# Attention phase: cost-driven interleaving of the unit schedule replaced by fixed position tables, with a regrouped pipeline fill

A Trainium2 kernel in raw Bass, reviewed for correctness before it was run.

## The reference

~~~python
import numpy as np
import jax
import jax.numpy as jnp
def _softmax(x, axis=-1):
    return jax.nn.softmax(x, axis=axis)
def _gelu(x):
    return jax.nn.gelu(x, approximate=True)
def _silu(x):
    return jax.nn.silu(x)
def _sigmoid(x):
    return jax.nn.sigmoid(x)
def _layernorm(x, axis=-1, eps=1e-05):
    m = jnp.mean(x, axis=axis, keepdims=True)
    v = jnp.var(x, axis=axis, keepdims=True)
    return (x - m) / jnp.sqrt(v + eps)
def _scatter_add(tgt, idx, src, axis=0):
    return tgt.at[idx].add(src)
def _segment_sum(src, seg, n):
    return jax.ops.segment_sum(src, seg, n)
kernel_name = 'mk_recurrent_d1_jaxref_r4_8e75fa'
def setup_inputs(seed: int=0):
    np.random.seed(seed)
    _w = jnp.asarray
    def _L0_attn_setup():
        import jax, jax.numpy as jnp
        import numpy as np
        from math import log, sqrt
        B, S, D, H = (2, 512, 256, 16)
        HD = D // H
        NUM_BUCKETS = 32
        MAX_DISTANCE = 128
        ROPE_BASE = 10000.0
        def _rope_cos_sin(seq_len, dim, base):
            inv_freq = 1.0 / base ** (jnp.arange(0, dim, 2, dtype=jnp.float32) / dim)
            t = jnp.arange(seq_len, dtype=jnp.float32)
            freqs = jnp.outer(t, inv_freq)
            emb = jnp.concatenate([freqs, freqs], axis=-1)
            return (jnp.cos(emb), jnp.sin(emb))
        def _rotate_half(t):
            d = t.shape[-1] // 2
            return jnp.concatenate([-t[..., d:], t[..., :d]], axis=-1)
        def _rel_pos_bucket(relative_position, num_buckets, max_distance):
            rp = -jnp.minimum(relative_position, 0)
            max_exact = num_buckets // 2
            is_small = rp < max_exact
            rp_f = jnp.maximum(rp.astype(jnp.float32), 1.0)
            large = max_exact + (jnp.log(rp_f / max_exact) / log(max_distance / max_exact) * (num_buckets - max_exact)).astype(jnp.int32)
            large = jnp.minimum(large, num_buckets - 1)
            return jnp.where(is_small, rp, large)
        key = jax.random.key(seed)
        kx, kq, kk, kv, ko, kr = jax.random.split(key, 6)
        scale = 0.02
        return {'x': jax.random.normal(kx, (B, S, D), dtype=jnp.float32), 'Wq': jax.random.normal(kq, (D, D), dtype=jnp.float32) * scale, 'Wk': jax.random.normal(kk, (D, D), dtype=jnp.float32) * scale, 'Wv': jax.random.normal(kv, (D, D), dtype=jnp.float32) * scale, 'Wo': jax.random.normal(ko, (D, D), dtype=jnp.float32) * scale, 'rel_emb': jax.random.normal(kr, (NUM_BUCKETS, H), dtype=jnp.float32) * scale}
    _L0_attn_in = _L0_attn_setup()
    def _L0_ffn_setup():
        import jax, jax.numpy as jnp
        import numpy as np
        E = 8
        H = 256
        F = 256
        K = 2
        B, T = (2, 256)
        key = jax.random.key(seed)
        k1, k2, k3, k4 = jax.random.split(key, 4)
        return {'hidden_states': jax.random.normal(k1, (B, T, H), dtype=jnp.float32), 'router_weight': jax.random.normal(k2, (E, H), dtype=jnp.float32), 'gate_up_proj': jax.random.normal(k3, (E, 2 * F, H), dtype=jnp.float32), 'down_proj': jax.random.normal(k4, (E, H, F), dtype=jnp.float32)}
    _L0_ffn_in = _L0_ffn_setup()
    _d = {'L0_attn_x': _L0_attn_in['x'], 'L0_attn_Wq': _L0_attn_in['Wq'], 'L0_attn_Wk': _L0_attn_in['Wk'], 'L0_attn_Wv': _L0_attn_in['Wv'], 'L0_attn_Wo': _L0_attn_in['Wo'], 'L0_attn_rel_emb': _L0_attn_in['rel_emb'], 'L0_ffn_router_weight': _L0_ffn_in['router_weight'], 'L0_ffn_gate_up_proj': _L0_ffn_in['gate_up_proj'], 'L0_ffn_down_proj': _L0_ffn_in['down_proj']}
    _x0 = _d['L0_attn_x']
    _d['L0_attn_x'] = jax.random.normal(jax.random.fold_in(jax.random.key(seed), 1), (8, 1024, 256), dtype=_x0.dtype)
    del _x0
    return _d
def reference(L0_attn_x, L0_attn_Wq, L0_attn_Wk, L0_attn_Wv, L0_attn_Wo, L0_attn_rel_emb, L0_ffn_router_weight, L0_ffn_gate_up_proj, L0_ffn_down_proj):
    def _L0_attn_ref(x, Wq, Wk, Wv, Wo, rel_emb):
        import jax, jax.numpy as jnp
        import numpy as np
        from math import log, sqrt
        B, S, D, H = (2, 512, 256, 16)
        HD = D // H
        NUM_BUCKETS = 32
        MAX_DISTANCE = 128
        ROPE_BASE = 10000.0
        def _rope_cos_sin(seq_len, dim, base):
            inv_freq = 1.0 / base ** (jnp.arange(0, dim, 2, dtype=jnp.float32) / dim)
            t = jnp.arange(seq_len, dtype=jnp.float32)
            freqs = jnp.outer(t, inv_freq)
            emb = jnp.concatenate([freqs, freqs], axis=-1)
            return (jnp.cos(emb), jnp.sin(emb))
        def _rotate_half(t):
            d = t.shape[-1] // 2
            return jnp.concatenate([-t[..., d:], t[..., :d]], axis=-1)
        def _rel_pos_bucket(relative_position, num_buckets, max_distance):
            rp = -jnp.minimum(relative_position, 0)
            max_exact = num_buckets // 2
            is_small = rp < max_exact
            rp_f = jnp.maximum(rp.astype(jnp.float32), 1.0)
            large = max_exact + (jnp.log(rp_f / max_exact) / log(max_distance / max_exact) * (num_buckets - max_exact)).astype(jnp.int32)
            large = jnp.minimum(large, num_buckets - 1)
            return jnp.where(is_small, rp, large)
        b, s, d = x.shape
        def heads_split(t):
            return t.reshape(b, s, H, HD).transpose(0, 2, 1, 3)
        q = heads_split(x @ Wq)
        k = heads_split(x @ Wk)
        v = heads_split(x @ Wv)
        cos, sin = _rope_cos_sin(s, HD, ROPE_BASE)
        q = q * cos + _rotate_half(q) * sin
        k = k * cos + _rotate_half(k) * sin
        pos = jnp.arange(s, dtype=jnp.int32)
        rel = pos[None, :] - pos[:, None]
        buckets = _rel_pos_bucket(rel, NUM_BUCKETS, MAX_DISTANCE)
        bias = rel_emb[buckets].transpose(2, 0, 1)[None]
        scores = jnp.einsum('bhqd,bhkd->bhqk', q, k) / sqrt(HD) + bias
        causal = jnp.tril(jnp.ones((s, s), dtype=bool))
        scores = jnp.where(causal, scores, jnp.float32(-1000000000.0))
        attn = jax.nn.softmax(scores, axis=-1)
        ctx = jnp.einsum('bhqk,bhkd->bhqd', attn, v)
        ctx = ctx.transpose(0, 2, 1, 3).reshape(b, s, d)
        return ctx @ Wo
    def _L0_ffn_ref(hidden_states, router_weight, gate_up_proj, down_proj):
        import jax, jax.numpy as jnp
        import numpy as np
        E = 8
        H = 256
        F = 256
        K = 2
        B, T = (2, 256)
        b, t, h_dim = hidden_states.shape
        h = hidden_states.reshape(-1, h_dim)
        logits = h @ router_weight.T
        probs = jax.nn.softmax(logits, axis=-1)
        top_v, top_i = jax.lax.top_k(probs, K)
        top_v = top_v / top_v.sum(axis=-1, keepdims=True)
        combine = (jax.nn.one_hot(top_i, E, dtype=top_v.dtype) * top_v[..., None]).sum(axis=1)
        combine = combine.T
        def body(acc, xs):
            gu, dp, w = xs
            gate, up = jnp.split(h @ gu.T, 2, axis=-1)
            out = jax.nn.silu(gate) * up @ dp.T
            return (acc + w[:, None] * out, None)
        acc0 = jnp.zeros_like(h)
        final, _ = jax.lax.scan(body, acc0, (gate_up_proj, down_proj, combine))
        return final.reshape(b, t, h_dim)
    x = L0_attn_x
    xn = _layernorm(x, axis=-1)
    s = _L0_attn_ref(xn, L0_attn_Wq, L0_attn_Wk, L0_attn_Wv, L0_attn_Wo, L0_attn_rel_emb)
    g = _silu(_L0_ffn_ref(xn, L0_ffn_router_weight, L0_ffn_gate_up_proj, L0_ffn_down_proj))
    x = x + s * g
    return x
_drawn_inputs = setup_inputs
def setup_inputs(seed=0):
    import zlib
    import numpy as np
    out = dict(_drawn_inputs(seed))
    spreads = {}
    factors = {'L0_attn_rel_emb': 3.414}
    for name, (base, spread) in spreads.items():
        noise = np.random.default_rng([zlib.crc32(name.encode()), seed]).standard_normal(out[name].shape)
        drawn = base * np.exp(spread * noise) if base else spread * noise
        out[name] = jnp.asarray(drawn.astype(out[name].dtype))
    for name, factor in factors.items():
        out[name] = (out[name] * factor).astype(out[name].dtype)
    return out
~~~

## The kernel before

This version passed the check below.

Parts that the change does not touch are left out, as marked.

~~~python
from contextlib import ExitStack
import concourse.bass as bass
from concourse import mybir
F32 = mybir.dt.float32
BF16 = mybir.dt.bfloat16
I32 = mybir.dt.int32
U32 = mybir.dt.uint32
ALU = mybir.AluOpType
ACT = mybir.ActivationFunctionType
AX = mybir.AxisListType
P = 128
B, S, D = 8, 1024, 256
H, HD = 16, 16
G = 4
NG = H // G
T = S // P
NT = B * T
KD = D // P
E, F = 8, 256
NU = B * NG
EPS = 1e-5
BIG = 1.0e30
LOWEST = -3.0e38
NBUCKET = 32
NREL = 2 * P + P
QCAP = B * S
NX = 2 * B * S // P + E
DUMMY = E * QCAP
NROW = DUMMY + E * P
QTERM = (0, 0, 0, 1, 1, 2)
KTERM = (0, 1, 2, 0, 1, 0)
NTERM = len(QTERM)
KROWS = NTERM * HD
MROWS = 3
def phase_a(nc, x, cst, xs, xT_dram, slots_dram, dl_dram, fvec_dram, frow_dram, tab, unused):
    with ExitStack() as ctx:
        def sb(name, shape, dt=F32):
            return ctx.enter_context(nc.sbuf_tensor("a_" + name, shape, dt))
        def sem(name):
            return ctx.enter_context(nc.semaphore("a_" + name))
        ps = ctx.enter_context(nc.psum_tensor("a_ps", [P, 8, 512], F32))
# ... lines 42 to 117 left out
        CST = 16 * 7
# ... lines 119 to 160 left out
        def _(pool):
            nc.gpsimd.memset(zero[:], 0.0).then_inc(zero_ready, 1)
            nc.gpsimd.iota(pcol[:], [[0, 1]], channel_multiplier=1,
                           allow_small_or_imprecise_dtypes=True).then_inc(iota_ready, 1)
            nc.gpsimd.iota(tnum[:], [[1, NX]], channel_multiplier=0,
                           allow_small_or_imprecise_dtypes=True).then_inc(iota_ready, 1)
            def scatter(blk, j):
                pool.wait_ge(xn_ready, blk * T + T)
# ... lines 169 to 206 left out
        def _(v):
            n = [0]
            V = nc.vector
# ... lines 210 to 222 left out
            def block_(i, j):
# ... lines 224 to 275 left out
                seq(V.tensor_copy(acum[:, 0, :], acum[:, T, :]))
                if not isinstance(i, int):
                    v.wait_ge(slot_stored[j], i * 32)
                for c in range(2):
# ... lines 280 to 286 left out
            start = 4
            per = first - start
            with v.Fori(1, B // 2) as i:
                n[0] = 0
                base[0] = i * per + start
                for j in range(2):
                    block_(i, j)
            assert n[0] == per
            n[0] = 0
            base[0] = start + per * (B // 2)
            v.wait_ge(cnt_psum, 1)
            v.wait_ge(iota_ready, 2)
# ... lines 299 to 325 left out
        def _(pe):
            M = nc.tensor
            pe.wait_ge(cst_loaded, CST)
            pe.wait_ge(dve, 4)
            M.matmul(ps[0:H, 4, 0:NREL], rel[:], fone[:, 0, :], start=True, stop=True)
            M.matmul(ps[0:H, 5, 0:NREL], rel[:], fone[:, 1, :], start=True, stop=True).then_inc(f_psum, 1)
            def block_(i, j):
                blk = i * 2 + j
                past = not isinstance(blk, int) or blk >= 1
                for c in range(4):
                    pe.wait_ge(xn_ready, blk * T + 2 * c + 2)
                    if past or c >= 2:
                        pe.wait_ge(xT_ready, blk * 4 + c - 1)
                    for k in range(KD):
# ... lines 340 to 355 left out
                M.matmul(ps[:, 3, 0:T * E], lower[:], both[:].rearrange("p t e -> p (t e)"),
                         start=True, stop=False)
                M.matmul(ps[:, 3, 0:T * E], ones[:], acum[:, 0:T, :].rearrange("p t e -> p (t e)"),
                         start=False, stop=True).then_inc(pos_psum, 1)
            for j in range(2):
                block_(0, j)
# ... lines 362 to 364 left out
            pe.wait_ge(pos_read, B)
            M.matmul(ps[:, 3, 0:E], ones[:], acum[:, T, :], start=True, stop=True).then_inc(cnt_psum, 1)
def phase_b(nc, cst, xs, ys, tab):
    U = 4
    with ExitStack() as ctx:
        def sb(name, shape, dt=F32):
            return ctx.enter_context(nc.sbuf_tensor("b_" + name, shape, dt))
        def sem(name):
            return ctx.enter_context(nc.semaphore("b_" + name))
        ps = ctx.enter_context(nc.psum_tensor("b_ps", [P, 8, 512], F32))
# ... lines 375 to 397 left out
        y_stored = [sem(f"y_stored{n}") for n in range(2)]
        def fixed(t):
            return isinstance(t, int)
        def loop(eng, body):
# ... lines 402 to 410 left out
        def _(sp):
# ... lines 412 to 414 left out
            def body(i, j):
                t = i * U + j
                if not fixed(t) or t >= U:
                    sp.wait_ge(xT_psum, t - U + 1)
                row = nc.sync.value_load(tab[0:1, 0, bass.ds(t, 1)], min_val=0, max_val=NROW - P)
# ... lines 420 to 431 left out
        def _(pe):
            M = nc.tensor
            pe.wait_ge(w_loaded, 48)
            def transpose_x(i, jj):
                t, j = i * U + jj, jj % U
                pe.wait_ge(x_loaded[j], (i + jj // U) * 16 + 16)
                if not fixed(t) or t >= 2:
                    pe.wait_ge(xT_ready, t - 1)
                for k in range(KD):
                    ins = M.transpose(xt_ps[:, j % 2, k * P:(k + 1) * P], xt[:, j, k * P:(k + 1) * P], ident[:])
                ins.then_inc(xT_psum, 1)
            def gate_up(t, j, e):
                pe.wait_ge(xT_ready, t + 1)
                if not fixed(t) or t >= 2:
                    pe.wait_ge(h_ready, t - 1)
                for k in range(KD):
# ... lines 448 to 451 left out
            def transpose_h(t, j):
                pe.wait_ge(h_ready, t + 1)
                if not fixed(t) or t >= 2:
                    pe.wait_ge(hT_ready, t - 1)
                for k in range(KD):
                    ins = M.transpose(ht_ps[:, j % 2, k * P:(k + 1) * P], h[:, j % 2, k * P:(k + 1) * P], ident[:])
                ins.then_inc(hT_psum, 1)
            def down(t, j, e):
                pe.wait_ge(hT_ready, t + 1)
                if not fixed(t) or t >= 2:
                    pe.wait_ge(y_ready, t - 1)
                for k in range(KD):
# ... lines 464 to 469 left out
            def body(i, j):
                t = i * U + j
                if not fixed(t) or t < NX - 1:
                    transpose_x(i, j + 1)
                gate_up(t, j, expert(t))
                if not fixed(t) or t >= 1:
                    transpose_h(t - 1, (j - 1) % U)
                if not fixed(t) or t >= 2:
                    down(t - 2, (j - 2) % U, expert(t - 2))
            transpose_x(0, 0)
# ... lines 480 to 484 left out
        def _(act):
            def copy_x(t, j):
                act.wait_ge(xT_psum, t + 1)
                if not fixed(t) or t >= 2:
                    act.wait_ge(gu_psum, t - 1)
                nc.scalar.copy(xT[:, j % 2].rearrange("p k s -> p (k s)"),
                               xt_ps[:, j % 2, 0:D]).then_inc(xT_ready, 1)
            def tanh(t, j):
                act.wait_ge(gu_psum, t + 1)
                if not fixed(t) or t >= 2:
                    act.wait_ge(ga_ready, t - 1)
                nc.scalar.activation(th[:, j % 2, :], gu_ps[:, j % 2, 0:F], ACT.Tanh,
                                     scale=0.5).then_inc(th_ready, 1)
            def copy_h(t, j):
                act.wait_ge(hT_psum, t + 1)
                if not fixed(t) or t >= 2:
                    act.wait_ge(y_psum, t - 1)
                nc.scalar.copy(hT[:, j % 2].rearrange("p k s -> p (k s)"),
                               ht_ps[:, j % 2, 0:F]).then_inc(hT_ready, 1)
            def body(i, j):
                t = i * U + j
                if not fixed(t) or t < NX - 1:
                    copy_x(t + 1, (j + 1) % U)
                tanh(t, j)
                if not fixed(t) or t >= 1:
                    copy_h(t - 1, (j - 1) % U)
            copy_x(0, 0)
# ... lines 512 to 514 left out
        def _(v):
            V = nc.vector
            def swiglu(t, j):
# ... lines 518 to 520 left out
                v.wait_ge(ga_ready, t + 1)
                if not fixed(t) or t >= 2:
                    v.wait_ge(hT_psum, t - 1)
                V.tensor_tensor(h[:, j % 2, :], gu_ps[:, j % 2, F:2 * F], ga[:, j % 2, :],
                                ALU.mult).then_inc(h_ready, 1)
            def copy_y(i, jj):
                t, j = i * U + jj, jj % U
                v.wait_ge(y_psum, t + 1)
                if not fixed(t) or t >= 2:
                    v.wait_ge(y_stored[j % 2], (i * (U // 2) + jj // 2) * 16)
                V.tensor_copy(y[:, j % 2, :], y_ps[:, j % 2, 0:D]).then_inc(y_ready, 1)
            def body(i, j):
                t = i * U + j
                swiglu(t, j)
                if not fixed(t) or t >= 2:
                    copy_y(i, j - 2)
            loop(v, body)
            copy_y(NX // U, -2)
            copy_y(NX // U, -1)
def phase_c(nc, cst, xT_dram, frow_dram, part_dram, ctx_dram):
    with ExitStack() as ctx:
        def sb(name, shape, dt=F32):
            return ctx.enter_context(nc.sbuf_tensor("c_" + name, shape, dt))
        def sem(name):
            return ctx.enter_context(nc.semaphore("c_" + name))
        ps = ctx.enter_context(nc.psum_tensor("c_ps", [P, 8, 512], F32))
        NS = 3
        st_ps = [ps[:, n, :] for n in range(NS)]
        o_ps = ps[:, 3:5].rearrange("p b n -> p (b n)")
        NR = 3
        ring = [ps[:, 5 + n, :] for n in range(NR)]
        PS = 2 * G
        ident = sb("ident", [P, P])
# ... lines 554 to 592 left out
        p2_ready = sem("p2_ready")
        part_stored = sem("part_stored")
        stack_loaded = [sem(f"stack_loaded{n}") for n in range(2)]
        max_done = sem("max_done")
        mx_ready = sem("mx_ready")
        mr_ready = sem("mr_ready")
        m_ready = sem("m_ready")
        m_loaded = sem("m_loaded")
        st_full = sem("st_full")
        biased = sem("biased")
        exped = sem("exped")
        pv_done = sem("pv_done")
        oT_ready = sem("oT_ready")
        o_ready = sem("o_ready")
        rs_ready = sem("rs_ready")
        cn_ready = sem("cn_ready")
        cn_stored = [sem(f"cn_stored{n}") for n in range(2)]
        NW = 4
        NSTACK = 6
        def max_items():
            out = []
            for qt in range(T):
                last = (qt + 1) * P
                near = min(last, 512)
                per = 512 // near
                for h0 in range(0, G, per):
                    out.append(("near", qt, h0, per, last - near, near))
                far = last - near
                if far:
                    per = 512 // far if far <= 256 else 1
                    for h0 in range(0, G, per):
                        out.append(("far", qt, h0, per, 0, far))
            return out
        MAXI = max_items()
        NMAX = len(MAXI)
        PROJ = [("proj", p) for p in range(T // 2)]
        QKT = [("qkT", c) for c in range(2)]
        PIECES = [(kt, h, c, min(S - kt * P, c + 512))
                  for kt in range(T) for h in range(G) for c in range(0, S - kt * P, 512)]
        NP = len(PIECES)
        UPTO = [sum(1 for p in PIECES if p[0] <= kt) for kt in range(T)]
        assert NP % NS == 0
        PV = [(kt, max(kt * P, c), c + 512) for kt in range(T) for c in (0, 512) if kt * P < c + 512]
        NPV = len(PV)
        PV_UPTO = [sum(1 for p in PV if p[0] <= kt) for kt in range(T)]
        def cost(it):
            if it[0] == "proj":
                return 1280, 0
            if it[0] == "qkT":
                return 450, 0
            if it[0] == "mT":
                return 100, 500
            kind, qt, h0, per, k0, keys = it
            wn = min(2 * P, keys)
            far = 90 + per * (keys - wn) if keys > wn else 0
            return 216, per * (70 + wn) + far if kind == "near" else 90 + per * keys
        LEAD = 7
        QKT_AT, PROJ_AT = 10, 20
        START = -3
        def plan(u):
            fixed = isinstance(u, int)
            maxi = [] if fixed and not -1 <= u < NU - 1 else list(MAXI)
            qkt = [] if fixed and not -2 <= u < NU - 2 else list(QKT)
            proj = [] if fixed and not -3 <= u < NU - 3 else list(PROJ)
            mT = [("mT",)] if maxi else []
            out = []
            if fixed and u < 0:
                return ([("ring", it) for it in qkt] + [("p1", c) for _, c in qkt]
                        + [("ring", it) for it in maxi[:8] + proj + maxi[8:] + mT])
            spent = [0, 0]
            own = []
            for kt in range(T):
                for h in range(G):
                    own += [("piece", q, p) for q, p in enumerate(PIECES) if p[:2] == (kt, h)]
                    if kt and h in (1, 2):
                        own += [("pv", *p) for p in [p for p in PV if p[0] == kt - 1][h - 1:h]]
            def own_cost(st):
                if st[0] == "pv":
                    return 1.67 * (st[3] - st[2]) + 20, 0
                kt, h, c, e = st[2]
                return 0.42 * (e - c), 0 if c else 70 + min(2 * P, e)
            total = [sum(own_cost(st)[e] for st in own)
                     + sum(cost(it)[e] for it in maxi + qkt + proj + mT) for e in range(2)]
            def spend(c):
                for e in range(2):
                    spent[e] += c[e] / max(total[e], 1)
            def emit(items):
                it = items.pop(0)
                out.append(("ring", it))
                spend(cost(it))
            before = {2: "last", 5: "back", 7: "norm"}
            for n in range(LEAD + 1):
                if n in before and (not fixed or u >= 1):
                    out.append((before[n],))
                if maxi and n < LEAD:
                    emit(maxi)
            second = []
            for n, st in enumerate(own):
                out.append(st)
                spend(own_cost(st))
                if second and n >= second[0]:
                    out += [("p1", 0), ("p1", 1)]
                    second = []
                while True:
                    if qkt and n >= QKT_AT:
                        emit(qkt)
                        second = [n + 4]
                    elif maxi and spent[1] <= spent[0]:
                        emit(maxi)
                        if not maxi:
                            break
                    elif mT and not maxi:
                        emit(mT)
                    elif proj and n >= PROJ_AT and spent[1] > spent[0]:
                        emit(proj)
                    else:
                        break
            for items in (maxi, mT, proj):
                while items:
                    emit(items)
            return out
        plans = {u: plan(u) for u in [*range(START, 1), 1, NU - 3, NU - 2, NU - 1]}
        def plan_of(u):
            return plans[u if isinstance(u, int) and u in plans else 1]
        def ring_of(u):
            return [st[1] for st in plan_of(u) if st[0] == "ring"]
        NI = len(ring_of(1))
        assert NI % NR == 0 and all(len(ring_of(u)) == NI for u in (-1, 0, 1))
        NFILL = sum(len(ring_of(u)) for u in range(START, -1))
        def ring_no(u, r):
            if isinstance(u, int) and u < -1:
                return sum(len(ring_of(w)) for w in range(START, u)) + r
            short = NI - len(ring_of(NU - 3)) if isinstance(u, int) and u == NU - 2 else 0
            return u * NI + (NI + NFILL - short + r)
        def bank_no(u, r):
            return ring_no(u if isinstance(u, int) else 1, r) % NR
        def run(eng, body):
            for u in range(START, NG):
                body(u, u // NG, u % NG)
            with eng.Fori(1, B - 1) as i:
                for j in range(NG):
                    body(i * NG + j, i, j)
            for j in range(NG):
                body(NU - NG + j, B - 1, j)
        def steps(u):
            r = 0
            for st in plan_of(u):
                if st[0] == "ring":
                    st = (*st, r)
                    r += 1
                yield st
        def later(u, n):
            return not isinstance(u, int) or u >= n
        block = ctx.enter_context(nc.Block())
        @block.sync
        def _(sp):
            def load_x(b):
                if later(b, 1):
                    sp.wait_ge(v_ready, b * NG * (T // 2))
                sp.dma_start(xT[:], xT_dram[bass.ds(b, 1)].rearrange("o p k s -> (o p) k s")
                             ).then_inc(x_loaded, 16)
            def load_stacks(u, j):
                for n, ready in enumerate((p0_ready, p1_ready, p2_ready)):
                    sp.wait_ge(ready, u * 2 + 2)
                    sp.dma_start(part_dram[n], part[n][:]).then_inc(part_stored, 16)
                sp.wait_ge(part_stored, u * 48 + 48)
                half = G * HD * S
                for stack, terms, at in ((qst, QTERM, 0), (kst, KTERM, half)):
                    t = 0
                    while t < NTERM:
                        step = terms[t + 1] - terms[t] if t + 1 < NTERM else 0
                        n = 1
                        while step >= 0 and t + n < NTERM and terms[t + n] - terms[t + n - 1] == step:
                            n += 1
                        src = bass.AP(tensor=part_dram.tensor, offset=terms[t] * 2 * half + at,
                                      ap=[[step * 2 * half, n], [G * S, HD], [1, G * S]])
                        sp.dma_start(stack[t * HD:(t + n) * HD, j % NG].rearrange("p h s -> p (h s)"),
                                     src).then_inc(stack_loaded[j % 2], 16)
# ... lines 771 to 783 left out
            def body(u, i, j):
                items = ring_of(u)
                if later(u, 1):
                    store(u - 1, (j - 1) % NG, i if j else i - 1)
                if QKT[0] in items:
                    if later(u, -1):
                        sp.wait_ge(stack_loaded[(j + 1) % 2], (i * 2 + (j + 1) // 2 + 1) * 16 * NSTACK)
                    load_stacks(u + 2, (j + 2) % NG)
                if MAXI[0] in items:
                    load_m(u + 1, (j + 1) % NG)
                if j == 0 and not (isinstance(i, int) and i == B - 1):
                    load_x(i + 1)
            run(sp, body)
            store(NU - 1, NG - 1, B - 1)
            for n in range(2):
                sp.wait_ge(cn_stored[n], 16 * (NU // 2))
        @block.tensor
        def _(pe):
            M = nc.tensor
            def take(u, r):
                k = 0
                if r >= NR:
                    it = ring_of(u)[r - NR]
                elif isinstance(u, int) and u == START:
                    return
                else:
                    prev = ring_of(u - 1) if isinstance(u, int) else ring_of(1)
                    it, k = prev[len(prev) - NR + r], -1
                if it[0] == "proj":
                    pe.wait_ge(v_ready, (u + (3 + k)) * (T // 2) + (it[1] + 1))
                elif it[0] == "qkT":
                    pe.wait_ge(flat_ready, (u + (2 + k)) * 2 + (it[1] + 1))
                elif it[0] == "mT":
                    pe.wait_ge(mr_ready, (u + (1 + k)) + 1)
                else:
                    pe.wait_ge(max_done, (u + (1 + k)) * NMAX + (MAXI.index(it) + 1))
            def proj(i, j, p, bank):
                if p == 0 and j % NG == 0:
                    pe.wait_ge(x_loaded, (i + j // NG) * 16 + 16)
                for t in range(2):
# ... lines 824 to 827 left out
                ins.then_inc(ring_full, 1)
            def qkT(u, c, bank):
                pe.wait_ge(qk_ready, u * 2 + c + 1)
                for t in range(4):
                    ins = M.transpose(bank[:, t * P:(t + 1) * P], qk[:, 4 * c + t, :], ident[:])
                ins.then_inc(ring_full, 1)
            def maxi(u, i, j, it, bank):
                if it == MAXI[0]:
                    pe.wait_ge(stack_loaded[j % 2], (i * 2 + (j // 2 + 1)) * (16 * NSTACK))
                kind, qt, h0, per, k0, keys = it
                for h in range(h0, h0 + per):
                    c = (h - h0) * keys
                    ins = M.matmul(bank[:, c:c + keys], qst[0:KROWS, j % NG, h, qt * P:(qt + 1) * P],
                                   kst[0:KROWS, j % NG, h, k0:k0 + keys], start=True, stop=True)
                ins.then_inc(ring_full, 1)
            def mT(u, bank):
                pe.wait_ge(mx_ready, u + 1)
                M.transpose(bank[0:G * T, 0:P], mx[:], ident[:]).then_inc(ring_full, 1)
            def piece(u, j, q, kt, h, c, e):
                if q == 0:
                    pe.wait_ge(m_loaded, u * 48 + 48)
                if later(u, 1) or q >= NS:
                    pe.wait_ge(exped, u * NP + q - NS + 1)
                M.matmul(st_ps[q % NS][:, 0:e - c], kst[0:KROWS + MROWS, j, h, kt * P:(kt + 1) * P],
                         qst[0:KROWS + MROWS, j, h, kt * P + c:kt * P + e],
                         start=True, stop=True).then_inc(st_full, 1)
            def pv(u, g, kt, c0, c1):
                pe.wait_ge(exped, u * NP + UPTO[kt])
                if kt == 0 and c0 == 0 and later(u, 1):
                    pe.wait_ge(cn_ready, u)
                for h in range(G):
                    ins = M.matmul(o_ps[32 * h:32 * h + 32, c0:c1], vst[:, g, kt, h, :],
                                   prob[:, (kt * G + h) % PS, c0 - kt * P:c1 - kt * P],
                                   start=(kt == 0), stop=(kt == (3 if c1 == 512 else T - 1)))
                ins.then_inc(pv_done, 1)
            def back(u):
                pe.wait_ge(oT_ready, u + 1)
                for t in range(T):
                    ins = M.transpose(o_ps[:, t * P:(t + 1) * P], oT[:, t * P:(t + 1) * P], ident[:])
                ins.then_inc(o_ready, 1)
            def body(u, i, j):
                for st in steps(u):
                    if st[0] == "piece":
                        piece(u, j, st[1], *st[2])
                    elif st[0] == "pv":
                        pv(u, j, *st[1:])
                    elif st[0] == "last":
                        pv(u - 1, (j - 1) % NG, *PV[-1])
                    elif st[0] == "back":
                        back(u - 1)
                    elif st[0] == "ring":
                        it, r = st[1:]
                        bank = ring[bank_no(u, r)]
                        take(u, r)
                        if it[0] == "proj":
                            proj(i, j + 3, it[1], bank)
                        elif it[0] == "qkT":
                            qkT(u + 2, it[1], bank)
                        elif it[0] == "mT":
                            mT(u + 1, bank)
                        else:
                            maxi(u + 1, i, j + 1, it, bank)
            pe.wait_ge(w_loaded, 16 * NW)
            pe.wait_ge(kones, 1)
            pe.wait_ge(vones, 2)
            run(pe, body)
            pv(NU - 1, NG - 1, *PV[-1])
            back(NU - 1)
        @block.vector
        def _(v):
            V = nc.vector
# ... lines 899 to 901 left out
            v.wait_ge(bias_loaded, 16 * 2 * H)
            def maxi(u, j, it, bank):
                kind, qt, h0, per, k0, keys = it
                bank = bank[:, 0:per * keys].rearrange("p (h k) -> p h k", h=per)
                out = mp[:].rearrange("p (h q) n -> p h q n", h=G)[:, h0:h0 + per, qt, :]
                if kind == "near":
                    wn = min(2 * P, keys)
                    if keys > wn:
                        V.tensor_reduce(out[:, :, 1], bank[:, :, 0:keys - wn], AX.X, ALU.max)
                    else:
                        v.sem_inc(passed, 1)
                    for h in range(per):
                        ins = V.tensor_tensor_reduce(
                            out=bank[:, h, keys - wn:keys], in0=bank[:, h, keys - wn:keys],
                            in1=biasT[:, (j % NG) * G + h0 + h, 2 * P - wn:2 * P],
                            scale=1.0, scalar=LOWEST, op0=ALU.add, op1=ALU.max,
                            accum_out=out[:, h, 0:1])
                else:
                    ins = V.tensor_reduce(out[:, :, 2], bank, AX.X, ALU.max)
                ins.then_inc(max_done, 1)
                if it == MAXI[-1]:
                    v.wait_ge(max_done, u * NMAX + NMAX)
                    V.tensor_reduce(mx[:], mp[:], AX.X, ALU.max).then_inc(mx_ready, 1)
            def mT(u, bank):
                if later(u, 1):
                    v.wait_ge(m_loaded, u * 48)
# ... lines 928 to 935 left out
                V.tensor_tensor(mpart[2][:], mr[:], mpart[1][:], ALU.subtract).then_inc(m_ready, 1)
            def add_bias(u, j, q, kt, h):
                v.wait_ge(st_full, u * NP + q + 1)
                w = min(2 * P, S - kt * P)
                V.tensor_tensor(st_ps[q % NS][:, 0:w], st_ps[q % NS][:, 0:w],
                                bias[:, j * G + h, 0:w], ALU.add).then_inc(biased, 1)
            def norm(u, i, jj):
                j = jj % NG
                v.wait_ge(o_ready, u + 1)
# ... lines 945 to 951 left out
            def body(u, i, j):
                for st in steps(u):
                    if st[0] == "piece" and st[2][2] == 0:
                        add_bias(u, j, st[1], *st[2][:2])
                    elif st[0] == "norm":
                        norm(u - 1, i, j - 1)
                    elif st[0] == "ring" and st[1][0] not in ("proj", "qkT"):
                        it, r = st[1:]
                        v.wait_ge(ring_full, ring_no(u, r) + 1)
                        if it[0] == "mT":
                            mT(u + 1, ring[bank_no(u, r)])
                        else:
                            maxi(u + 1, j + 1, it, ring[bank_no(u, r)])
            run(v, body)
            norm(NU - 1, B - 1, NG - 1)
        @block.scalar
        def _(act):
# ... lines 969 to 974 left out
            act.wait_ge(vones, 2)
            def proj(u, j, p, bank):
                src = bank.rearrange("p (t c) -> p t c", t=2)
                w = 2 * G * HD
                at = slice(2 * p, 2 * p + 2)
                nc.scalar.copy(qkf[:, at, :], src[:, :, 0:w]).then_inc(qkf_ready, 1)
                nc.scalar.copy(vst[:, j % NG, at, :, 0:HD],
                               src[:, :, w:w + G * HD].rearrange("p t (h z) -> p t h z", z=HD)).then_inc(v_ready, 1)
            def qkT(u, c, bank):
                at = slice(c * 512, (c + 1) * 512)
                if later(u, 1) and c == 0:
                    act.wait_ge(part_stored, u * 48)
                nc.scalar.copy(part[0][:, at], bank).then_inc(p0_ready, 1)
                nc.scalar.copy(rest[:, at], bank).then_inc(flat_ready, 1)
            def second(u, c):
                act.wait_ge(rest_ready, u * 2 + c + 1)
                nc.scalar.copy(part[1][:, c * 512:(c + 1) * 512],
                               rest[:, c * 512:(c + 1) * 512]).then_inc(p1_ready, 1)
            def piece(u, q, kt, h, c, e):
                if h == 0 and c == 0 and (later(u, 1) or kt >= 2):
                    act.wait_ge(pv_done, u * NPV + (PV_UPTO[kt - 2] if kt >= 2 else kt - 1))
                if c == 0:
                    act.wait_ge(biased, u * (T * G) + (kt * G + h + 1))
                else:
                    act.wait_ge(st_full, u * NP + q + 1)
                nc.scalar.activation(prob[:, (kt * G + h) % PS, c:e], st_ps[q % NS][:, 0:e - c],
                                     ACT.Exp).then_inc(exped, 1)
            def copy_o(u):
                act.wait_ge(pv_done, u * NPV + NPV)
                nc.scalar.copy(oT[:], o_ps).then_inc(oT_ready, 1)
            def body(u, i, j):
                for st in steps(u):
                    if st[0] == "piece":
                        piece(u, st[1], *st[2])
                    elif st[0] == "last":
                        copy_o(u - 1)
                    elif st[0] == "p1":
                        second(u + 2, st[1])
                    elif st[0] == "ring" and st[1][0] in ("proj", "qkT"):
                        it, r = st[1:]
                        act.wait_ge(ring_full, ring_no(u, r) + 1)
                        if it[0] == "proj":
                            proj(u + 3, j + 3, it[1], ring[bank_no(u, r)])
                        else:
                            qkT(u + 2, it[1], ring[bank_no(u, r)])
            run(act, body)
            copy_o(NU - 1)
        @block.gpsimd
        def _(pool):
# ... lines 1024 to 1027 left out
            def unit(u):
# ... lines 1029 to 1031 left out
                for c in range(2):
                    at = slice(4 * c, 4 * c + 4)
                    pool.wait_ge(qkf_ready, u * 4 + (2 * c + 2))
                    if later(u, 1) or c:
                        pool.wait_ge(qk_ready, u * 2 + c)
                    nc.gpsimd.tensor_tensor(ra[:], qkf[:, at, :], cos[:, at, :], ALU.mult).then_inc(rope_step, 1)
                    for o in range(2):
                        to, of = slice(o * wh, (o + 1) * wh), slice((1 - o) * wh, (2 - o) * wh)
                        nc.gpsimd.tensor_tensor(halves(rb[:])[:, :, :, to], halves(qkf[:, at, :])[:, :, :, of],
                                                halves(sin[:, at, :])[:, :, :, to], ALU.mult).then_inc(rope_step, 1)
                    pool.wait_ge(rope_step, u * 6 + (3 * c + 3))
                    nc.gpsimd.tensor_tensor(qk[:, at, :], ra[:], rb[:], ALU.add).then_inc(qk_ready, 1)
                for c in range(2):
                    at = slice(c * 512, (c + 1) * 512)
                    pool.wait_ge(flat_ready, u * 2 + (c + 1))
                    nc.gpsimd.tensor_tensor(rest[:, at], rest[:, at], part[0][:, at],
                                            ALU.subtract).then_inc(rest_ready, 1)
                for c in range(2):
                    at = slice(c * 512, (c + 1) * 512)
                    pool.wait_ge(p1_ready, u * 2 + (c + 1))
                    nc.gpsimd.tensor_tensor(part[2][:, at], rest[:, at], part[1][:, at],
                                            ALU.subtract).then_inc(p2_ready, 1)
            unit(0)
            with pool.Fori(1, NU) as u:
                unit(u)
def phase_d(nc, x, cst, ctx_dram, ys, slots_dram, dl_dram, unused, out):
    with ExitStack() as ctx:
        def sb(name, shape, dt=F32):
            return ctx.enter_context(nc.sbuf_tensor("d_" + name, shape, dt))
        def sem(name):
            return ctx.enter_context(nc.semaphore("d_" + name))
        ps = ctx.enter_context(nc.psum_tensor("d_ps", [P, 8, 512], F32))
# ... lines 1064 to 1142 left out
        def _(pe):
            M = nc.tensor
# ... lines 1145 to 1177 left out
        def _(v):
            V = nc.vector
# ... lines 1180 to 1182 left out
            for e in range(1, E):
                V.tensor_scalar(yg[:], slot[:], float(e * QCAP), None, ALU.is_ge).then_inc(y_step, 1)
                v.wait_ge(y_step, 2 * e)
                V.scalar_tensor_tensor(out=yf[:], in0=yg[:], scalar=unused[:, e - 1:e], in1=yf[:],
                                       op0=ALU.mult, op1=ALU.subtract, reverse1=True).then_inc(y_step, 1)
                v.wait_ge(y_step, 2 * e + 1)
            V.tensor_copy(yi[:], yf[:]).then_inc(yi_ready, 1)
# ... lines 1190 to 1227 left out
def build(nc, x, cst, out):
    xs = nc.dram_tensor("queue_x", [NROW, D], F32, kind="Internal").ap()
    ys = nc.dram_tensor("tiles_y", [NX * P, D], F32, kind="Internal").ap()
    xT_dram = nc.dram_tensor("xT", [B, P, KD, S], F32, kind="Internal").ap()
    slots_dram = nc.dram_tensor("slots", [B, P, 2 * T], U32, kind="Internal").ap()
    dl_dram = nc.dram_tensor("logit_diff", [B, P, T], F32, kind="Internal").ap()
    fvec_dram = nc.dram_tensor("bias_by_distance", [H, 2, NREL], F32, kind="Internal").ap()
    frow_dram = nc.dram_tensor("bias_rows", [H, P, 2, NREL], F32, kind="Internal").ap()
    part_dram = nc.dram_tensor("parts", [3, P, S], BF16, kind="Internal").ap()
    ctx_dram = nc.dram_tensor("context", [B * S, D], F32, kind="Internal").ap()
    with nc.sbuf_tensor("tile_table", [1, 2, NX], I32) as tab, nc.sbuf_tensor("unused", [P, E], F32) as unused:
# ... lines 1239 to 1279 left out
def kernel(L0_attn_x, L0_attn_Wq, L0_attn_Wk, L0_attn_Wv, L0_attn_Wo, L0_attn_rel_emb,
# ... lines 1281 to 1303 left out
    aps = {n: nc.dram_tensor("in_" + n, a.shape, mybir.dt.from_np(a.dtype), kind="ExternalInput").ap()
           for n, a in data.items()}
    out = nc.dram_tensor("out", [B * S, D], F32, kind="ExternalOutput").ap()
# ... lines 1307 to 1310 left out
~~~

## The change

Each trip of the attention phase interleaves one unit's score and value matmuls with work for later units: row maxima, projections, q/k transposes and the transpose of the maxima. The change drops the cost model that chose the interleaving. It lists instead, in `MAX_AT`, `QKT_AT`, `PROJ_AT`, `MT_AT` and `P1_AT`, the place among the unit's own steps (`OWN`) at which each extra item goes, and in `END_AT` the places of last, back and norm in the list at position 0. The fill trips are simplified too: transposes and projections first, then the second split, then the maxima.

~~~diff
--- before.py
+++ after.py
@@ -634,84 +634,49 @@
         assert NP % NS == 0
         PV = [(kt, max(kt * P, c), c + 512) for kt in range(T) for c in (0, 512) if kt * P < c + 512]
         NPV = len(PV)
         PV_UPTO = [sum(1 for p in PV if p[0] <= kt) for kt in range(T)]
-        def cost(it):
-            if it[0] == "proj":
-                return 1280, 0
-            if it[0] == "qkT":
-                return 450, 0
-            if it[0] == "mT":
-                return 100, 500
-            kind, qt, h0, per, k0, keys = it
-            wn = min(2 * P, keys)
-            far = 90 + per * (keys - wn) if keys > wn else 0
-            return 216, per * (70 + wn) + far if kind == "near" else 90 + per * keys
-        LEAD = 7
-        QKT_AT, PROJ_AT = 10, 20
+        OWN = []
+        for kt in range(T):
+            for h in range(G):
+                OWN += [("piece", q, p) for q, p in enumerate(PIECES) if p[:2] == (kt, h)]
+                if kt and h in (1, 2):
+                    OWN += [("pv", *p) for p in [p for p in PV if p[0] == kt - 1][h - 1:h]]
+        MAX_AT = (0, 0, 0, 0, 0, 2, 3, 3, 5, 7, 9, 10, 12, 13, 14, 15, 19, 19, 21, 23, 24, 24, 27, 29,
+                  31, 32, 32, 34, 37, 38, 39, 39, 44, 44, 46, 48, 50, 51)
+        QKT_AT = (9, 13)
+        PROJ_AT = (19, 29, 44, 50)
+        MT_AT = 55
+        P1_AT = 18
+        END_AT = (2, 5, 6)
         START = -3
+        assert len(MAX_AT) == NMAX
         def plan(u):
             fixed = isinstance(u, int)
-            maxi = [] if fixed and not -1 <= u < NU - 1 else list(MAXI)
-            qkt = [] if fixed and not -2 <= u < NU - 2 else list(QKT)
-            proj = [] if fixed and not -3 <= u < NU - 3 else list(PROJ)
-            mT = [("mT",)] if maxi else []
+            todo = []
+            if not fixed or -1 <= u < NU - 1:
+                todo += [*zip(MAX_AT, MAXI), (MT_AT, ("mT",))]
+            if not fixed or -2 <= u < NU - 2:
+                todo += [*zip(QKT_AT, QKT)]
+            if not fixed or u < NU - 3:
+                todo += [*zip(PROJ_AT, PROJ)]
+            if fixed and u < 0:
+                late = [("ring", it) for _, it in todo if it not in QKT + PROJ]
+                early = [("ring", it) for _, it in todo if it in QKT + PROJ]
+                split = [("p1", c) for c in range(2)] if u > START else []
+                return early + split + late
             out = []
-            if fixed and u < 0:
-                return ([("ring", it) for it in qkt] + [("p1", c) for _, c in qkt]
-                        + [("ring", it) for it in maxi[:8] + proj + maxi[8:] + mT])
-            spent = [0, 0]
-            own = []
-            for kt in range(T):
-                for h in range(G):
-                    own += [("piece", q, p) for q, p in enumerate(PIECES) if p[:2] == (kt, h)]
-                    if kt and h in (1, 2):
-                        own += [("pv", *p) for p in [p for p in PV if p[0] == kt - 1][h - 1:h]]
-            def own_cost(st):
-                if st[0] == "pv":
-                    return 1.67 * (st[3] - st[2]) + 20, 0
-                kt, h, c, e = st[2]
-                return 0.42 * (e - c), 0 if c else 70 + min(2 * P, e)
-            total = [sum(own_cost(st)[e] for st in own)
-                     + sum(cost(it)[e] for it in maxi + qkt + proj + mT) for e in range(2)]
-            def spend(c):
-                for e in range(2):
-                    spent[e] += c[e] / max(total[e], 1)
-            def emit(items):
-                it = items.pop(0)
-                out.append(("ring", it))
-                spend(cost(it))
-            before = {2: "last", 5: "back", 7: "norm"}
-            for n in range(LEAD + 1):
-                if n in before and (not fixed or u >= 1):
-                    out.append((before[n],))
-                if maxi and n < LEAD:
-                    emit(maxi)
-            second = []
-            for n, st in enumerate(own):
-                out.append(st)
-                spend(own_cost(st))
-                if second and n >= second[0]:
+            for n in range(len(OWN) + 1):
+                here = [("ring", it) for at, it in todo if at == n]
+                if n == 0 and (not fixed or u >= 1):
+                    ring_here = len(here)
+                    for at, step in reversed([*zip(END_AT, ("last", "back", "norm"))]):
+                        here.insert(min(at, ring_here), (step,))
+                out += here
+                if n == P1_AT and any(it in QKT for _, it in todo):
                     out += [("p1", 0), ("p1", 1)]
-                    second = []
-                while True:
-                    if qkt and n >= QKT_AT:
-                        emit(qkt)
-                        second = [n + 4]
-                    elif maxi and spent[1] <= spent[0]:
-                        emit(maxi)
-                        if not maxi:
-                            break
-                    elif mT and not maxi:
-                        emit(mT)
-                    elif proj and n >= PROJ_AT and spent[1] > spent[0]:
-                        emit(proj)
-                    else:
-                        break
-            for items in (maxi, mT, proj):
-                while items:
-                    emit(items)
-            return out
+                out += [("step", *st) for st in OWN[n:n + 1]]
+            return [st[1:] if st[0] == "step" else st for st in out]
         plans = {u: plan(u) for u in [*range(START, 1), 1, NU - 3, NU - 2, NU - 1]}
         def plan_of(u):
             return plans[u if isinstance(u, int) and u in plans else 1]
         def ring_of(u):
~~~

## The check

The check is the build for the chip, then a run in the instruction-level simulator with its race detector on. The run must end, and the outputs must be finite and agree with the reference within bounds. The ways it can end:

A. it passes
B. a data race: two accesses to the same memory (SBUF, PSUM or DRAM) that nothing orders, a PSUM bank conflict among them
C. a semaphore race: a wait that different increments can meet, or an increment or clear that is not ordered with a wait and can change what the wait sees
D. deadlock or hang: instructions wait on each other for ever, whether the build finds the cycle, the simulator stops, or the run times out
E. NaN or inf turns up in an output or on the way
F. wrong values: finite, but they differ from the reference by more than the check allows
G. a read of memory that was never written or still holds another tile's data, or an access out of bounds
H. the build refuses the kernel: no space, an operand or instruction that the hardware rules do not allow, or a check of the builder such as low-precision accumulation
I. the chip stops the program with an error

## The review, before the run

PE, ACT and DVE walk the same `plan_of(u)` list. A wait is therefore safe from deadlock if what it needs stands earlier in that list, or comes from SP or Pool work that does. The arithmetic and operands are untouched, so order and counts are what can break.

**Counts.**
- `MAXI` has 1+2+4+4+5+6+8+8 = 38 items and `MAX_AT` has 38 entries.
- With one mT, two qkT and four proj, `NI` = 45, divisible by `NR` = 3.
- Trips -3, -2 and -1 hold 4, 6 and 45 items, so `NFILL` = 10 and `ring_no(-1, 0)` = 10.
- Trip 29 drops the four projections (41 items), which `short` = 4 corrects for trip 30. Trip 31 has no ring items.
- `OWN` has 48 pieces and 11 pv steps, 59 in all. Every position is at most 55 and `n` runs to 59, so no item is lost.

**Order inside position 0.** Five maxima stand there, so `ring_here` = 5. The reversed inserts go to 5, 5 and 2, giving m0 m1 last m2 m3 m4 back norm. In trip 31 they give last, back, norm. The `o_ps` chain (`pv_done`, `oT_ready`, `o_ready`, `cn_ready`) keeps its order.

**Ring banks.** `take` looks up the item three places back. The last three items of a steady trip are now proj 3, maximum 37 and mT; after trips -1 and 29 they are maxima 36 and 37 and mT. For integer trips `take` reads the real previous list. Symbolic trips use plan 1, which matches trips 3 to 27. Each kind waits on its consumer's semaphore. The Trainium skill's PSUM page says two engines on one bank and quadrant collide; these waits separate them.

**`qkf`, single buffer.** ACT's `proj(u+3)` overwrites what Pool read for unit u+2, with no direct wait. The order comes through qkT(u+2, 1): `pe.wait_ge(qk_ready, u * 2 + c + 1)`, then `ring_full`, then ACT. qkT stands at 9 and 13 and the first proj at 19. In fill trips `todo` lists QKT before PROJ. Safe.

**`vst`, four slots.** `proj(u+3)` writes the slot of unit u-1, last read by the "last" step. ACT's `copy_o` waits for that `pv_done` at position 0, before 19. Safe.

**`part` and `rest`.** ACT's qkT waits `part_stored` for the preceding unit. p1 at 18 follows both qkT copies, and its `rest_ready` needs only those. p1 runs for trips -2 to 29, hence units 0 to 31, matching Pool's 32 units.

**Maxima.** The last maximum is at 51 and mT at 55. `mx_ready` precedes the PE transpose, and DVE passes mT before the next trip writes `mp`. `load_m(u+1)` completes through SP before piece 0 of the next trip needs `m_loaded`.

**SP.** `load_x` waits for proj 3 (position 50) of the same trip, and its data is needed at 19 of the next. `load_stacks(u+2)` needs p1 of trip u. Neither closes a cycle.

**Pieces and pv.** `OWN` is the old list, so the `exped`, `biased`, `pv_done` and `prob` slot waits hold as before. The "step" tag is stripped before return.

**Least trust: the fill.** In trip -2, p1 of unit 0 now follows four projections of unit 1. Those need only x and free banks, not Pool. In trip -1, qkT(1) needs Pool to finish unit 0, hence p1(0) at the end of trip -2, which is earlier. ACT's qkT(1) waits `part_stored` ≥ 48, which SP reaches in trip -2. The first maximum waits for stack 0, also loaded in SP's trip -2. No cycle appears.

A: 0.91, B: 0.025, C: 0.01, D: 0.03, E: 0.005, F: 0.01, G: 0.005, H: 0.005, I: 0.

Forecast: A.

## The result

The version passed the check.

## An earlier try

An earlier version of this change deadlocked:

~~~text
DeadlockException: Deadlock detected!
simulate(): machine quiescent with 39 timeline(s) still parked — deadlock:
  core 0 I-10184: parked on SemWait { wait: SyncWait { sync_type: semaphore, id: 179, ant_name: Some("c_o_ready"), wait_mode: sem_ge_imm, wait_value: Some(31), wait_reg: None }, receive_overhead_ns: 7 }
  core 0 I-10186: parked on DeviceAcquire { device: Engine { engine: DVE, component: WAIT_STAGE }, role: OTHER, parts: DeviceParts { mask: 65535, mode: 0 } }
  core 0 I-12309: parked on SemWait { wait: SyncWait { sync_type: semaphore, id: 177, ant_name: Some("c_pv_done"), wait_mode: sem_ge_imm, wait_value: Some(372), wait_reg: None }, receive_overhead_ns: 8 }
  core 0 I-12311: parked on DeviceAcquire { device: Engine { engine: Activation, component: WAIT_STAGE }, role: OTHER, parts: DeviceParts { mask: 65535, mode: 0 } }
  core 0 I-12504: parked on SemWait { wait: SyncWait { sync_type: semaphore, id: 96, ant_name: Some("barrier_Pool_Activation_PE_DVE_SP_gather"), wait_mode: sem_ge_imm, wait_value: Some(4), wait_reg: None }, receive_overhead_ns: 8 }
[cut]
~~~

From that version to this one:

~~~diff
--- before.py
+++ after.py
@@ -662,20 +662,21 @@
             if fixed and u < 0:
                 late = [("ring", it) for _, it in todo if it not in QKT + PROJ]
                 early = [("ring", it) for _, it in todo if it in QKT + PROJ]
                 split = [("p1", c) for c in range(2)] if u > START else []
                 return early + split + late
             out = []
             for n in range(len(OWN) + 1):
                 here = [("ring", it) for at, it in todo if at == n]
                 if n == 0 and (not fixed or u >= 1):
+                    ring_here = len(here)
                     for at, step in reversed([*zip(END_AT, ("last", "back", "norm"))]):
-                        here.insert(at, (step,))
+                        here.insert(min(at, ring_here), (step,))
                 out += here
                 if n == P1_AT and any(it in QKT for _, it in todo):
                     out += [("p1", 0), ("p1", 1)]
                 out += [("step", *st) for st in OWN[n:n + 1]]
             return [st[1:] if st[0] == "step" else st for st in out]
         plans = {u: plan(u) for u in [*range(START, 1), 1, NU - 3, NU - 2, NU - 1]}
         def plan_of(u):
             return plans[u if isinstance(u, int) and u in plans else 1]
         def ring_of(u):
~~~

## Why

**What holds the kernel up.** PE, ACT and DVE all take their order from the same `plan_of(u)`; SP reads it only to see which loads a trip needs. A wait is safe from deadlock when the step that satisfies it stands earlier in that list, or comes from SP or Pool work that itself needs only earlier steps. The edit moves steps and changes no operand, so the risk lies in relative order and in counts.

**Last, back, norm.** This is the riskiest place, and the earlier try decides it. PE's `last` raises `pv_done`, ACT's `copy_o` turns that into `oT_ready`, PE's `back` turns that into `o_ready`, and DVE's `norm` waits on it. So `last` must precede `back` in PE's list.

The steps are placed by reversed insertion at 6, 5 and 2. With five maxima at position 0, both versions give m0 m1 last m2 m3 m4 back norm. Trip 31 has no ring items, so `here` starts empty. In the earlier try, `here.insert(at, (step,))` clamped each index to the current end of the list and so appended: norm, then back, then last.

On PE, `back(30)` then stood before `pv(30)` of `last`:
- `back(30)` runs `pe.wait_ge(oT_ready, u + 1)`, that is 31.
- That count comes from ACT's `copy_o(30)`, which waits for 30·12 + 12 = 372 on `pv_done`.
- Increment 372 comes from the `last` step, behind `back(30)` on PE itself.

The report shows ACT parked at `c_pv_done` 372 and DVE at `c_o_ready` 31, which is `norm(30)`. A piece with kt = 1 in trip 31 also waits for 372, but `copy_o(30)` comes earlier in ACT's list, so ACT stops there first. PE's own entry is not in the printed lines; its place at `back(30)` follows from the code.

The passing version uses `here.insert(min(at, ring_here), (step,))`, with `ring_here` taken before the inserts. With `ring_here` = 0, each step goes in front of the one inserted before it, which gives last, back, norm. That is the only difference between the two versions, so the clamp removed the deadlock.

**Ring banks.** Trips -3, -2 and -1 hold 4, 6 and 45 items, and a steady trip holds 45, a multiple of `NR` = 3. Trip 29 holds 41, and `short` = 4 starts trip 30 at number 1401, which is 1360 + 41. `take` waits for the consumer of the item three places back, and for trips with integer `u` it reads the real previous list. A `PROJ_AT` one entry short would leave `NI` at 44 and stop at `assert NI % NR == 0` (not run).

**`qkf`.** ACT's `proj(u+3)` overwrites what Pool read for unit u+2. Both copies of qkT(u+2), at 9 and 13, come before the first projection at 19, and PE's qkT follows `pe.wait_ge(qk_ready, u * 2 + c + 1)`. Projections placed before 9 would lose that ordering (not run).

**The second split.** `act.wait_ge(rest_ready, u * 2 + c + 1)` needs both qkT copies from ACT itself. `P1_AT` = 18 is past 13. A value from 9 to 12 would make ACT wait for its own later copy (not run).

**The maxima.** The last maximum is at 51 and mT at 55. If mT came first, PE would wait on `mx_ready` for a maximum behind it in its own stream (not run).

**Fill trips.** In trips -2 and -1 the projections now precede p1. They need banks and x, and qkT comes before them. Pool reaches unit 1 only after p1 of unit 0, which closes trip -2, ahead of qkT(1) in trip -1.

**Not settled.** Nothing shown tells whether the tables are faster than the cost model. The passing run covers this one set of positions.

## On a chip

The Trainium skill's page "VectorE: DVE Perf Modes" reports a trn2 fault in which high-rate semaphore increments from one engine can deadlock another, and advises spacing dense on-completion increments from multiple engines. This phase increments semaphores from PE, ACT, DVE and Pool, and the tables change their spacing. Nothing shown says that the simulator models this fault, so its pass leaves that open. Speed on a chip rests on nothing shown.

## The review in hindsight

The forecast was right. The deciding step was "In trip 31 they give last, back, norm". It worked the insertion out for the trip with an empty position 0, which is the trip where the earlier try deadlocked. Counting the trips (4, 6, 45, then 41 with `short` = 4) and placing qkT before proj closed the ring and `qkf` correctly.

One weakness is the ranking. The review wrote "Least trust: the fill", while the place that had failed in the earlier try was the end steps in the last trip. There the line `here.insert(min(at, ring_here), (step,))`, together with the reversed loop around it, keeps `last` ahead of `back`. The review gave the resulting order without quoting that line, and did not say that plain `insert(at, ...)` on an empty list would reverse the three steps.

## What to carry to other kernels

When a schedule is built by inserting steps at fixed indices, evaluate the list for every shape of trip, above all the last one, where optional items are missing. Python's `insert` past the end appends, so reversed insertion into a list that is too short can reverse the steps, as it did here with an empty one. After any reordering shared by several engines, check each chain that leaves an engine and returns to it: the step that starts the chain must stand before the step that waits for its end.
